# A change to a kernel

A Trainium2 kernel in raw Bass. Each change is traced through the code before it is run; then its result is given, and at the end why.

## The inputs

The reference program's inputs, by name, type and shape:

~~~text
x: float32 [3125, 128]
src: int32 [103125]
dst: int32 [103125]
edge_attr_10: float32 [103125, 10]
edge_attr_4: float32 [103125, 4]
edge_weight: float32 [103125]
node_vec1: float32 [3125, 1]
L0_gnn_W_neigh1: float32 [128, 128]
L0_gnn_b_neigh1: float32 [128]
L0_gnn_W_self1: float32 [128, 128]
L0_gnn_b_self1: float32 [128]
L0_gnn_W_neigh2: float32 [128, 128]
L0_gnn_b_neigh2: float32 [128]
L0_gnn_W_self2: float32 [128, 128]
L0_gnn_b_self2: float32 [128]
L1_gnn_W1: float32 [128, 128]
L1_gnn_b1: float32 [128]
L1_gnn_W2: float32 [128, 64]
L1_gnn_b2: float32 [64]
L1_gnn_W3: float32 [64, 128]
L1_gnn_b3: float32 [128]
L1_gnn_W4: float32 [128, 128]
L1_gnn_b4: float32 [128]
L2_gnn_W_fc1: float32 [10, 100]
L2_gnn_W_fc2: float32 [100, 128]
L2_gnn_W_sc0: float32 [32, 32]
L2_gnn_W_sc1: float32 [32, 32]
L2_gnn_W_l1_0: float32 [32, 32]
L2_gnn_W_l1_1: float32 [32, 32]
L2_gnn_W_l2_0: float32 [64, 32]
L2_gnn_W_l2_1: float32 [64, 32]
L2_gnn_W_alpha: float32 [64, 1]
L3_gnn_ip_w1: float32 [128, 256]
L3_gnn_ip_b1: float32 [256]
L3_gnn_ip_ln_w: float32 [256]
L3_gnn_ip_ln_b: float32 [256]
L3_gnn_ip_w2: float32 [256, 128]
L3_gnn_ip_b2: float32 [128]
L3_gnn_pn_w: float32 [128]
L3_gnn_pn_b: float32 [128]
L3_gnn_ta_w1: float32 [1, 128]
L3_gnn_ta_b1: float32 [128]
L3_gnn_ta_ln_w: float32 [128]
L3_gnn_ta_ln_b: float32 [128]
L3_gnn_ta_w2: float32 [128, 128]
L3_gnn_ta_b2: float32 [128]
L3_gnn_g1_w: float32 [128, 128]
L3_gnn_g1_att_src: float32 [4, 32]
L3_gnn_g1_att_dst: float32 [4, 32]
L3_gnn_g1_ew: float32 [128, 128]
L3_gnn_g1_att_edge: float32 [4, 32]
L3_gnn_g1_b: float32 [128]
L3_gnn_g2_w: float32 [128, 128]
L3_gnn_g2_att_src: float32 [4, 32]
L3_gnn_g2_att_dst: float32 [4, 32]
L3_gnn_g2_ew: float32 [128, 128]
L3_gnn_g2_att_edge: float32 [4, 32]
L3_gnn_g2_b: float32 [128]
L3_gnn_n1_w: float32 [128]
L3_gnn_n1_b: float32 [128]
L3_gnn_n2_w: float32 [128]
L3_gnn_n2_b: float32 [128]
~~~

## The kernel

This version passes the check below. Parts that the changes do not touch are left out, as marked.

~~~python
from contextlib import ExitStack
import numpy as np
import concourse.bass as bass
# ... lines 4 to 9 stand in the diff
P = 128
N = 3125
E = 103125
D = 128
MUL = 32
HEADS = 4
C = D // HEADS
BUCKETS = -(-N // P)
NP = BUCKETS * P
TILES = -(-E // P)
EP = TILES * P
RUN = TILES
ITEMS = TILES + BUCKETS - 1
RING = 16
TURNS = -(-ITEMS // RING)
ITEMS_RUN = TURNS * RING
IBLK = -(-ITEMS_RUN // P)
IPAD = IBLK * P
# ... lines 28 to 30 left out
BIG = 1e30
FAR = float(1 << 20)
LN_EPS = 1e-5
CHUNKS = [(c, min(c + 512, NP)) for c in range(0, NP, 512)]
# ... lines 35 to 40 stand in the diff
        "lnbb", "ipb2", "pnw", "pnb", "tab2", "g1b", "g2b", "n1w", "n1b", "n2w", "n2b"]
def gnn_kernel(nc, io, out):
    with ExitStack() as ctx:
        def sb(name, shape, dt=F32):
            return ctx.enter_context(nc.sbuf_tensor(name, shape, dt))
        sems = {}
        def S(name):
            if name not in sems:
                sems[name] = ctx.enter_context(nc.semaphore(name))
            return sems[name]
        def dram(name, shape, dt=F32):
            return nc.dram_tensor(name, shape, dt).ap()
        ps = ctx.enter_context(nc.psum_tensor("ps", [P, 8 * 512], F32))
        acc = ps[:, 0:NP]
        side = ps[:, 7 * 512:8 * 512]
        W = sb("weights", [P, len(WEIGHTS) * P])
# ... lines 57 to 59 left out
        ident = w["ident"]
        wfc1 = sb("wfc1", [10, 100])
        att = sb("att", [P, 16])
        attw = sb("attw", [P, 8])
        ones = sb("ones", [P, 2 * P])
# ... lines 65 to 73 stand in the diff
        dloc = sb("dloc", [P, IPAD])
        srcI = sb("srcI", [P, IPAD], I32)
        src_scan = sb("src_scan", [P, RUN], I32)
# ... lines 77 to 84 stand in the diff
            return node[:, i * BUCKETS:(i + k) * BUCKETS]
        nodeid, cnt, rowptr, nextptr, deg, invdeg, has, dinv = (nd(i) for i in range(8))
        a8, aeloop8 = nd(8, 8), nd(16, 8)
        nodei = sb("nodei", [P, 3 * BUCKETS], I32)
        rowsel, end_i, start_i = (nodei[:, i * BUCKETS:(i + 1) * BUCKETS] for i in range(3))
        gat = sb("gat", [P, 24 * BUCKETS])
# ... lines 91 to 96 stand in the diff
        keepT = sb("keepT", [8, 2 * P])
        carry = hot[0:8, 0:P + 1]
# ... lines 99 to 113 stand in the diff
        pen_keep = big[:, 6 * SLOT:6 * SLOT + RUN]
# ... lines 115 to 119 left out
        sh_rows = edge[:, 0:IBLK * 512]
        shT = edge[:, 3 * NP:3 * NP + 4 * IPAD]
        after = 3 * NP + 4 * IPAD
# ... lines 123 to 128 left out
        edgew = rows[:, 0:4 * D]
# ... lines 130 to 141 stand in the diff
        def _(sp):
            def load(dst, src, sem="loads"):
                sp.dma_start(dst, src).then_inc(S(sem), 16)
# ... lines 145 to 148 left out
            load(V[:], io["vectors"])
# ... lines 150 to 156 stand in the diff
            sp.dma_start(rp_d[NP:NP + P].rearrange("(p b) -> p b", p=P), small[:, 0:1]).then_inc(S("rp_out"), 16)
# ... lines 158 to 162 left out
            for r in range(2):
                sp.dma_start(item_d[r].rearrange("(c p) -> p c", p=P),
                             item_i[:, r * IBLK:(r + 1) * IBLK]).then_inc(S("item_out"), 16)
# ... lines 166 to 168 left out
            sp.wait_ge(S("slots_free"), 1)
# ... lines 170 to 192 stand in the diff
            load(edgew[:, 2 * D:4 * D], io["att_edge"].to_broadcast([P, 2 * D]), "ew_in")
# ... lines 194 to 206 left out
            for g in range(2):
# ... lines 208 to 214 stand in the diff
                sp.wait_ge(S("run8_out"), 16)
# ... lines 216 to 225 left out
        def _(pool):
            pool.iota(iota[:], [[1, P]], base=0, channel_multiplier=0,
                      allow_small_or_imprecise_dtypes=True).then_inc(S("iotas"), 1)
            pool.iota(nodeid, [[P, BUCKETS]], base=0, channel_multiplier=1,
# ... lines 230 to 235 stand in the diff
            for b in range(BUCKETS):
                gather(G[2][:, b * P:(b + 1) * P].bitcast(I32), io["dst_rows"], rowsel[:, b:b + 1], "ptr_rows")
            pool.wait_ge(S("items_ready"), 1)
            for c in range(IBLK):
# ... lines 240 to 259 stand in the diff
                pool.wait_ge(S("asrc_out"), 16 * (g + 1))
# ... lines 261 to 275 left out
                pool.wait_ge(S("p_out"), 16 * (g + 1))
# ... lines 277 to 284 stand in the diff
                for a, b in CHUNKS:
                    for k, (wt, x) in enumerate(pairs):
                        last = pe.matmul(ps[:, a:b], wt, x[:, a:b], start=(k == 0), stop=(k == len(pairs) - 1))
                last.then_inc(S(sem), 1)
            def turn(x, sem):
                for b in range(BUCKETS):
                    last = pe.transpose(ps[:, b * P:(b + 1) * P], x[:, b * P:(b + 1) * P], ident)
                last.then_inc(S(sem), 1)
# ... lines 293 to 299 left out
            def norm(xs, n):
                avg = ones[:, 0:P] if len(xs) == 1 else ones[:, P:2 * P]
                dense([(avg, x) for x, _ in xs], "norm_mean")
                pe.wait_ge(S("norm_sq"), n)
                dense([(avg, q) for _, q in xs], "norm_var")
            def small_turn(n, k):
                pe.wait_ge(S("scan_last"), n)
# ... lines 307 to 327 stand in the diff
            pe.wait_ge(S("item_f32"), 1)
            for k in range(2):
                for c in range(IBLK):
                    last = pe.transpose(ps[:, k * 1024 + c * P:k * 1024 + (c + 1) * P],
# ... lines 332 to 370 stand in the diff
            def edge_w(i, k, u):
# ... lines 372 to 399 left out
            for u in range(3):
# ... lines 401 to 407 stand in the diff
            pe.wait_ge(S("layer_done"), 3)
            pe.matmul(side[:, 0:2], ones[:, 0:P], small[:, 16:18], start=True, stop=True).then_inc(S("tw_mean"), 1)
            pe.wait_ge(S("tw_sqs"), 1)
            pe.matmul(side[:, 8:11], ones[:, 0:P], small[:, 22:25], start=True, stop=True).then_inc(S("tw_moments"), 1)
# ... lines 412 to 464 left out
            for g in range(2):
# ... lines 466 to 468 left out
                for b in range(BUCKETS):
                    last = pe.matmul(side[:, b * 8:(b + 1) * 8], G[1][:, b * P:(b + 1) * P], att[:, 8 * g:8 * g + 8],
                                     start=True, stop=True, skip_group_check=True)
                last.then_inc(S("a8_ps"), 1)
                turn(G[1], "rowsT")
                pe.wait_ge(S("a8"), g + 1)
                small_turn(2 + 3 * g, 4)
# ... lines 476 to 485 stand in the diff
                norm([(G[0], G[2])], 6 + g)
            pe.wait_ge(S("norm_in"), 7)
            norm([(G[0], G[2])], 8)
            pe.wait_ge(S("layer_done"), 4)
            turn(G[0], "outT")
        @block.scalar
        def _(act):
            def norm(xs, n):
                act.wait_ge(S("norm_cent"), n)
                for x, q in xs:
                    last = nc.scalar.activation(q, x, ACT.Square)
                last.then_inc(S("norm_sq"), 1)
                act.wait_ge(S("norm_var"), n)
                nc.scalar.activation(xs[0][1], acc, ACT.Sqrt, bias=eps[:]).then_inc(S("norm_std"), 1)
            def rows_out(n):
                act.wait_ge(S("rowsT"), n)
                if n > 1:
                    act.wait_ge(S("table_out"), 16 * (n - 1))
# ... lines 504 to 522 stand in the diff
                    act.wait_ge(S("hid_ps"), i * RING + (u + RING + 1))
                    act.wait_ge(S("w_ps"), i * RING + (u + 1))
                    nc.scalar.activation(hid_ring[:, (u % 4) * P:(u % 4 + 1) * P],
                                         ps[0:100, (u % 2) * 512:(u % 2) * 512 + P], ACT.Silu,
                                         scale=float(1 / np.sqrt(10.0))).then_inc(S("silu"), 1)
# ... lines 528 to 530 left out
            act.sem_inc(S("tw_tanh"), 2)
            with act.Fori(0, ZTURNS) as i:
                for q in range(TW_STEPS):
                    act.wait_ge(S("tw2"), i * TW_STEPS + (q + TW_STEPS + 1))
                    act.wait_ge(S("tw3"), i + 1)
# ... lines 536 to 551 stand in the diff
                nc.scalar.activation(z, z, ACT.Exp).then_inc(S("prob"), 1)
                norm([(G[0], G[2])], 6 + g)
                act.wait_ge(S("elu_min"), g + 1)
# ... lines 555 to 561 stand in the diff
            vec = nc.vector
            count = [0]
            def link(ins):
                count[0] += 1
                ins.then_inc(S("dve_link"), 1)
                dve.wait_ge(S("dve_link"), count[0])
            def wide(a, k):
                return a.unsqueeze(2).to_broadcast([P, a.shape[1], k])
# ... lines 570 to 575 stand in the diff
            link(vec.memset(small[:, 0:1], float(E)))
# ... lines 577 to 609 left out
            vec.reciprocal(dinv, dinv).then_inc(S("nodevec_ready"), 1)
            th = thresh[:, 0:BUCKETS - 1]
            link(vec.tensor_copy(thresh_i[:], th))
# ... lines 613 to 618 stand in the diff
                                   wide(item_n, BUCKETS - 1), ALU.is_lt))
# ... lines 620 to 623 left out
            vec.tensor_copy(item_i[:, IBLK:2 * IBLK], item_t).then_inc(S("items_ready"), 1)
# ... lines 625 to 629 left out
            vec.tensor_tensor(cut(G[3][:, 0:IPAD], P), cut(G[3][:, 0:IPAD], P), wide(item_off, P),
                              ALU.subtract).then_inc(S("item_f32"), 1)
            dve.wait_ge(S("item_f32"), 1)
# ... lines 633 to 672 stand in the diff
                            weigh(i, i * RING + (u - HALF), u - HALF)
                        elif not first:
# ... lines 675 to 681 stand in the diff
                with dve.Fori(1, TURNS) as i:
                    turn_(i, False)
                for u in range(HALF):
                    weigh(TURNS - 1, TURNS * RING + u - HALF, u + HALF)
                passed(m)
            def norm(xs, n):
                dve.wait_ge(S("norm_mean"), n)
                for x, q in xs:
                    last = vec.tensor_tensor(x, x, acc, ALU.subtract)
                last.then_inc(S("norm_cent"), 1)
                dve.wait_ge(S("norm_std"), n)
# ... lines 693 to 725 stand in the diff
                y0, y1 = row[:, 0:MUL], cut(row[:, MUL:P], MUL)
# ... lines 727 to 730 left out
                tmp = mul_tmp[:, (u % 2) * 160:(u % 2 + 1) * 160]
# ... lines 732 to 738 stand in the diff
# ... lines 739 to 747 left out
            def add_up(i, k, u):
# ... lines 749 to 753 left out
                vec.tensor_tensor(dst, dst, cut(ps[:, o:o + 256], P), ALU.add).then_inc(S("summed"), 1)
# ... lines 755 to 761 stand in the diff
                        if not last:
# ... lines 763 to 765 left out
            dve.sem_inc(S("msg"), 2)
# ... lines 767 to 772 left out
            for u in range(HALF + 2):
# ... lines 774 to 787 stand in the diff
            w1b1, lnw = small[:, 20:22], small[:, 18:19]
            link(vec.tensor_tensor(w1b1, small[:, 16:18], side[:, 0:2], ALU.subtract))
            vec.tensor_tensor(small[:, 22:24], w1b1, w1b1[:, 0:1].to_broadcast([P, 2]), ALU.mult)
            vec.tensor_tensor(small[:, 24:25], w1b1[:, 1:2], w1b1[:, 1:2], ALU.mult).then_inc(S("tw_sqs"), 1)
# ... lines 792 to 852 left out
            for h in range(8):
                last = vec.tensor_tensor_scan(fill_v[:, :, h], keep[:], ae_v[:, :, h], 0.0, ALU.mult, ALU.add)
            link(last)
            across(fill_v, 8, False, ALU.mult, ALU.add, 0.0).then_inc(S("run8"), 1)
# ... lines 857 to 863 stand in the diff
            link(vec.tensor_copy(G[3], G[5]))
            vec.tensor_scalar(G[0], G[0], 0.0, 10.0, ALU.max, ALU.min).then_inc(S("gat_in"), 1)
            dve.wait_ge(S("aeloop_rows"), 16 * BUCKETS)
            link(vec.tensor_tensor(cut(aeloop8, 8), cut(aeloop8, 8), wide(invdeg, 8), ALU.mult))
            link(vec.tensor_tensor(cut(aeloop8, 8), cut(aeloop8, 8), wide(has, 8), ALU.mult))
            for g in range(2):
# ... lines 870 to 931 left out
# ... lines 932 to 938 stand in the diff
                dve.wait_ge(S("gatT"), g + 1)
                link(vec.scalar_tensor_tensor(G[0], acc, v[f"g{g + 1}b"], G[0], ALU.add, ALU.add))
                vec.tensor_scalar(G[0], G[0], 10.0, -10.0, ALU.min, ALU.max).then_inc(S("norm_in"), 1)
# ... lines 942 to 952 left out
            vec.tensor_tensor(G[0], G[0], G[3], ALU.add).then_inc(S("norm_in"), 1)
            norm([(G[0], G[2])], 8)
            dve.sem_inc(S("layer_done"), 1)
def layouts(x):
    def pad(a, *shape):
        out = np.zeros(shape, a.dtype)
        out[tuple(slice(0, n) for n in a.shape)] = a
        return out
# ... lines 961 to 973 left out
    split = [MUL + MUL * c + u for c in range(3)]
# ... lines 975 to 1006 left out
    for g in range(2):
        for j, name in enumerate(("src", "dst")):
# ... lines 1009 to 1015 stand in the diff
        "ea4_rows": pad(x["edge_attr_4"], EP, 4).reshape(TILES, 4 * P),
# ... lines 1017 to 1031 left out
    io = {k: nc.dram_tensor(f"in_{k}", a.shape, mybir.dt.from_np(a.dtype), kind="ExternalInput").ap()
          for k, a in arrays.items()}
# ... lines 1034 to 1037 left out
~~~

## The check

Each version is built for the chip and then run in the instruction-level simulator with its race detector on. The run must end, and the outputs must be finite and agree with the reference within bounds. A version can fail by a data race, a semaphore race, a deadlock, NaN or inf, wrong values, a read of memory that it has not written, or a refusal by the build. The simulator fills memory that was never written with NaN and refuses most reads of bytes that still belong to an earlier tile. The race detector takes semaphore waits and drains, with what follows from them, as order. Queue order serves between TensorE's matmuls and transposes, except in the row-tile case below; on another engine it does not order a compute instruction's write after an earlier compute instruction's read, whatever the distance. It also counts as data races, when nothing orders them, two engines on one PSUM bank and 32-partition quadrant, reads included; two matmuls from different row tiles of one tiling mode into one bank and quadrant; and two Pool instructions in which different Q7 cores both read or both write the same 16 partitions, the cores being counted from each operand's start partition. A wait on an engine's compute instruction covers its earlier compute instructions. Most reads of SBUF or PSUM bytes last written under another tensor's name are refused, padding included.

## Change 1, to the kernel above

~~~diff
--- before.py
+++ after.py
@@ -4,6 +4,9 @@
 from concourse import mybir
 F32 = mybir.dt.float32
 I32 = mybir.dt.int32
+BF16 = mybir.dt.bfloat16
+F16 = mybir.dt.float16
+F8 = mybir.dt.float8e4
 ALU = mybir.AluOpType
 ACT = mybir.ActivationFunctionType
 AX = mybir.AxisListType.X
@@ -35,6 +38,13 @@
 TW_COLS = 416
 TW_STEPS = ZR * P // TW_COLS
 SLOT = 3232
+MID = NP // 2
+GROUP = 4
+CRING = 4
+MOST = 15
+CSPLIT = NP // 2
+PASSES = 6
+COUNTS = BUCKETS * NP // 4
 WEIGHTS = ["wn1", "ws1", "wn2", "ws2", "gcn0", "gcn1", "gcn2", "gcn3", "wy", "wsc", "wl2a", "wl2b",
            "walpha", "wfc2", "ipw1a", "ipw1b", "ipw2a", "ipw2b", "taw2", "gw0", "gw1", "ident"]
 VECS = ["bn1", "bs1", "bn2", "bs2", "gb0", "gb1", "gb2", "gb3", "ipb1a", "ipb1b", "lnwa", "lnwb", "lnba",
@@ -65,9 +75,10 @@
         zeros = sb("zeros", [1, P])
         iota = sb("iota", [P, P])
         eps = sb("eps", [P, 1])
-        big = sb("big", [P, 7 * SLOT])
+        mem = sb("mem", [P, 7 * SLOT + 20 * RUN])
+        big = mem[:, 0:7 * SLOT]
         G = [big[:, i * SLOT:i * SLOT + NP] for i in range(7)]
-        edge = sb("edge", [P, 20 * RUN])
+        edge = mem[:, 7 * SLOT:7 * SLOT + 20 * RUN]
         fillw = edge[:, 0:8 * RUN]
         ae = edge[:, 8 * RUN:16 * RUN]
         z = edge[:, 16 * RUN:20 * RUN]
@@ -77,8 +88,9 @@
         keep = sb("keep", [P, RUN])
         still = sb("still", [P, RUN])
         bk_row = sb("bk_row", [1, IPAD], I32)
-        rows = sb("rows", [P, RING * P])
-        hot = sb("hot", [P, RING * P])
+        rings = sb("rings", [P, 2 * RING * P])
+        rows = rings[:, 0:RING * P]
+        hot = rings[:, RING * P:2 * RING * P]
         idx_ring = sb("idx_ring", [P, 2 * ZR], I32)
         node = sb("node", [P, 24 * BUCKETS])
         def nd(i, k=1):
@@ -91,6 +103,8 @@
         zmax, sseg, ploop, rs = (gat[:, 4 * i * BUCKETS:4 * (i + 1) * BUCKETS] for i in range(4))
         am = gat[:, 16 * BUCKETS:24 * BUCKETS]
         small = sb("small", [P, 48])
+        over = gat[:, 0:BUCKETS + 1]
+        flag = sb("flag", [1, 1], I32)
         item_f, thresh = rows[:, 0:8 * IBLK], rows[:, P:P + BUCKETS]
         item_i = sb("item_i", [P, 2 * IBLK], I32)
         thresh_i = sb("thresh_i", [P, BUCKETS - 1], I32)
@@ -99,15 +113,27 @@
         carry_in = sb("carry_in", [P, 8])
         rp_d = dram("rp_d", [NP + P])
         item_d = dram("item_d", [2, IPAD], I32)
+        alt_tab = dram("alt_tab", [NP, D])
         nodevec_d = dram("nodevec_d", [2, NP])
-        tabs = [io["x_rows"]] + [dram(f"tab{i}", [NP, D]) for i in range(1, 9)]
+        tabs = [dram(f"tab{i}", [NP, D]) for i in range(3)]
         seg_d = dram("seg_d", [EP, 8])
         run8_d = dram("run8_d", [EP, 8])
         run4_d = [dram(f"run4_{i}", [EP, 4]) for i in range(4)]
         p_d = [dram(f"p_{i}", [EP, 4]) for i in range(2)]
         asrc_d = [dram(f"asrc_{i}", [NP, 4]) for i in range(2)]
         tw_d = dram("tw_d", [3, EP])
-        invdeg_bc, dinv_bc, attr_bc = G[0], G[1], G[1]
+        deg_bc, xT, attr_bc = G[0], G[1], G[5]
+        parts16 = [mem[:, 4 * SLOT + i * CSPLIT:4 * SLOT + (i + 1) * CSPLIT].bitcast(BF16) for i in range(3)]
+        rest = rings[:, 0:NP]
+        counts = mem[:, 7 * SLOT + 20 * RUN - COUNTS:7 * SLOT + 20 * RUN].bitcast(F8) \
+            .rearrange("p (s d) -> p s d", s=BUCKETS)
+        assert 4 * SLOT + 3 * CSPLIT <= 7 * SLOT + 20 * RUN - COUNTS
+        src_hot = mem[:, 2 * SLOT:2 * SLOT + CRING * CSPLIT].bitcast(BF16)
+        dst_hot = hot[:, 0:CRING * P // 2].bitcast(BF16)
+        node_iota = G[5]
+        node_iota16 = G[4][:, 0:CSPLIT].bitcast(F16)
+        src_f = G[4][:, CSPLIT:CSPLIT + IPAD]
+        over_junk = G[5][:, 0:CSPLIT].bitcast(BF16)
         tw_ring = big[0:3, 0:2 * ZR * P]
         tw_act, tw_th = G[2][:, 0:ZR * P], G[3][:, 0:ZR * P]
         run = big[:, 5 * SLOT:5 * SLOT + 4 * RUN]
@@ -130,12 +156,15 @@
         z_v, run_v = (a.rearrange("p (j h) -> p j h", h=4) for a in (z, run))
         fill_v, ae_v = (a.rearrange("p (j h) -> p j h", h=8) for a in (fillw, ae))
         t_time, t_tr, t_r, t_one, t_std, t_var = (fillw[:, i * RUN:(i + 1) * RUN] for i in range(6))
-        LOADS = 7
+        LOADS = 6
         HALF = RING // 2
         INV, INV2 = float(1 / np.sqrt(MUL)), float(1 / np.sqrt(2 * MUL))
         def hold(eng, sem, val):
             eng.wait_ge(sem, val)
             eng.sem_inc(S("holds"), 1)
+        def alt_flag(eng):
+            eng.wait_ge(S("flag"), 1)
+            return eng.value_load(flag[0:1, 0:1], min_val=0, max_val=1)
         ctx.enter_context(nc.allow_non_contiguous_dma(reason="small node-major arrays"))
         block = ctx.enter_context(nc.Block())
         @block.sync
@@ -150,7 +179,6 @@
             load(src_scan[:], io["src_rows"].rearrange("t e -> (t e)").rearrange("(p j) -> p j", p=P))
             load(wfc1[:], io["wfc1"])
             load(att[:], io["att"])
-            load(G[5], io["xT"])
             load(small[:, 16:20], io["ta_cols"])
             sp.wait_ge(S("rowptr_ready"), 1)
             sp.dma_start(rp_d[0:NP].rearrange("(b p) -> p b", p=P), rowptr).then_inc(S("rp_out"), 16)
@@ -170,23 +198,35 @@
             sp.dma_start(nodevec_d[0].rearrange("(b p) -> p b", p=P), invdeg).then_inc(S("nodevec_out"), 16)
             sp.dma_start(nodevec_d[1].rearrange("(b p) -> p b", p=P), dinv).then_inc(S("nodevec_out"), 16)
             sp.wait_ge(S("nodevec_out"), 32)
-            load(invdeg_bc, nodevec_d[0:1, :].to_broadcast([P, NP]), "nodevec_in")
-            load(dinv_bc, nodevec_d[1:2, :].to_broadcast([P, NP]), "nodevec_in")
+            load(deg_bc, nodevec_d[0:1, :].to_broadcast([P, NP]), "nodevec_in")
+            load(xT, io["xT"], "x_in")
             def store_table(i):
                 sp.wait_ge(S("table_rows"), i)
-                sp.dma_start(tabs[i].rearrange("(b p) f -> p b f", p=P),
+                sp.dma_start(tabs[i - 1].rearrange("(b p) f -> p b f", p=P),
                              G[4].rearrange("p (b f) -> p b f", f=D)).then_inc(S("table_out"), 16)
-            for i in range(1, 6):
-                store_table(i)
+            def alt_table(n):
+                sp.wait_ge(S("y"), n + 1)
+                sp.dma_start(alt_tab.rearrange("(b p) f -> p b f", p=P),
+                             G[2].rearrange("p (b f) -> p b f", f=D)).then_inc(S("alt_table_out"), 16)
+            alt = alt_flag(sp)
+            for n in range(2):
+                with sp.If(alt > 0):
+                    alt_table(n)
+            sp.wait_ge(S("agg"), 2)
+            load(deg_bc, nodevec_d[1:2, :].to_broadcast([P, NP]), "nodevec_in")
+            for n in range(2, PASSES):
+                with sp.If(alt > 0):
+                    alt_table(n)
             sp.wait_ge(S("layer_done"), 2)
+            load(deg_bc, nodevec_d[0:1, :].to_broadcast([P, NP]), "nodevec_in")
             load(attr_bc, io["attr"].to_broadcast([P, NP]), "attr_in")
-            store_table(6)
+            store_table(1)
             with sp.Fori(0, TURNS) as i:
                 for u in range(RING):
                     t = sp.value_load(item_d[1:2, bass.ds(i * RING + u, 1)], min_val=0, max_val=TILES - 1)
                     sp.wait_ge(S("hid_ps"), i * RING + (u + 1))
                     sp.dma_start(ea_ring[:, u * P:(u + 1) * P],
-                                 io["ea10T"][:, bass.ds(t * P, P)]).then_inc(S(f"ea_in{u}"), 16)
+                                 io["ea10T"][:, bass.ds(t * P, P)]).then_inc(S(f"ea_in{u // 4}"), 16)
             sp.wait_ge(S("layer_done"), 3)
             load(t_time, io["ew_jp"].rearrange("(p j) -> p j", p=P), "ew_in")
             load(edgew[:, 0:2 * D], io["edgew"], "ew_in")
@@ -208,7 +248,7 @@
                 sp.wait_ge(S("a8"), g + 1)
                 sp.dma_start(asrc_d[g].rearrange("(b p) h -> p b h", p=P),
                              a8.rearrange("p (b h) -> p b h", h=8)[:, :, 0:4]).then_inc(S("asrc_out"), 16)
-                store_table(7 + g)
+                store_table(2 + g)
                 sp.wait_ge(S("runmax"), g + 1)
                 sp.dma_start(run4_d[2 * g].rearrange("(p j) h -> p (j h)", p=P), run).then_inc(S("runmax_out"), 16)
                 sp.wait_ge(S("seg_out"), 16 * BUCKETS * (g + 1))
@@ -230,6 +270,8 @@
                       allow_small_or_imprecise_dtypes=True).then_inc(S("iotas"), 1)
             pool.iota(item_f[:, 0:IBLK], [[P, IBLK]], base=0, channel_multiplier=1,
                       allow_small_or_imprecise_dtypes=True).then_inc(S("iotas"), 1)
+            pool.iota(node_iota, [[1, NP]], base=-MID, channel_multiplier=0,
+                      allow_small_or_imprecise_dtypes=True).then_inc(S("node_iota"), 1)
             def gather(dst, table, index, sem):
                 pool.indirect_dma_start(dst, None, table, bass.IndirectOffsetOnAxis(index, 0)).then_inc(S(sem), 16)
             pool.wait_ge(S("rowsel_ready"), 1)
@@ -240,20 +282,25 @@
                 ix = item_i[:, IBLK + c:IBLK + c + 1]
                 gather(G[3][:, c * P:(c + 1) * P].bitcast(I32), io["dst_rows"], ix, "item_rows")
                 gather(G[4][:, c * P:(c + 1) * P].bitcast(I32), io["src_rows"], ix, "item_rows")
-                gather(sh_rows[:, c * 512:(c + 1) * 512], io["ea4_rows"], ix, "sh_rows")
-            def gather_pass(n, table):
+            def gather_pass(n, table, pre=""):
                 with pool.Fori(0, TURNS) as i:
                     for u in range(RING):
                         if u % HALF == 0:
-                            hold(pool, S("idx_ready"), i * 2 + (2 * n * TURNS + u // HALF + 1))
-                        gather(rows[:, u * P:(u + 1) * P], table, idx_ring[:, u:u + 1], f"row_in{u}")
+                            hold(pool, S(pre + "idx_ready"), i * 2 + (2 * n * TURNS + u // HALF + 1))
+                        gather(rows[:, u * P:(u + 1) * P], table, idx_ring[:, u:u + 1], f"{pre}row_in{u // GROUP}")
             def node_gather(dst, table, sem, width):
                 for b in range(BUCKETS):
                     gather(dst[:, b * width:(b + 1) * width], table, end_i[:, b:b + 1], sem)
-            for n in range(7):
-                if n:
-                    pool.wait_ge(S("table_out"), 16 * n)
-                gather_pass(n, tabs[n])
+            alt = alt_flag(pool)
+            for n in range(PASSES):
+                with pool.If(alt > 0):
+                    pool.wait_ge(S("alt_table_out"), 16 * (n + 1))
+                    gather_pass(n, alt_tab, "alt_")
+            pool.wait_ge(S("layer_done"), 2)
+            for c in range(IBLK):
+                gather(sh_rows[:, c * 512:(c + 1) * 512], io["ea4_rows"], item_i[:, IBLK + c:IBLK + c + 1], "sh_rows")
+            pool.wait_ge(S("table_out"), 16)
+            gather_pass(0, tabs[0])
             pool.wait_ge(S("run8_out"), 16)
             node_gather(aeloop8, run8_d, "aeloop_rows", 8)
             for g in range(2):
@@ -277,8 +324,8 @@
                 for c in range(IBLK):
                     gather(prob_rows[:, c * 512:(c + 1) * 512], p_d[g].rearrange("(t e) h -> t (e h)", e=P),
                            item_i[:, IBLK + c:IBLK + c + 1], "prob_rows")
-                pool.wait_ge(S("table_out"), 16 * (7 + g))
-                gather_pass(7 + g, tabs[7 + g])
+                pool.wait_ge(S("table_out"), 16 * (2 + g))
+                gather_pass(1 + g, tabs[1 + g])
         @block.tensor
         def _(pe):
             def dense(pairs, sem):
@@ -307,21 +354,49 @@
                 pe.transpose(side[0:k, 0:P], small[:, 32:32 + k], ident).then_inc(S("scan_lastT"), 1)
                 pe.wait_ge(S("scan_carry"), n)
                 pe.transpose(side[:, 256:256 + k], carry[0:k, 0:P], ident[0:k, 0:k]).then_inc(S("scan_carryT"), 1)
-            def gather_pass(n, m, by_node=False):
-                for k in range(7):
-                    pe.matmul(ps[:, k * 512:(k + 1) * 512], zeros[:], W[0:1, 0:512], start=True, stop=False,
-                              skip_group_check=True)
+            def gather_pass(n, m, by_node=False, pre=""):
+                clear()
                 with pe.Fori(0, TURNS) as i:
                     for u in range(RING):
                         b = pe.value_load(bk_row[0:1, bass.ds(i * RING + u, 1)], min_val=0, max_val=BUCKETS - 1)
-                        if not by_node:
-                            pe.wait_ge(S(f"row_in{u}"), i * 16 + 16 * (n * TURNS + 1))
-                        pe.wait_ge(S("item_ready"), i * RING + (m * ITEMS_RUN + u + 1))
+                        if not by_node and u % GROUP == 0:
+                            pe.wait_ge(S(f"{pre}row_in{u // GROUP}"), i * (16 * GROUP) + 16 * GROUP * (n * TURNS + 1))
+                        pe.wait_ge(S(pre + "item_ready"), i * RING + (m * ITEMS_RUN + u + 1))
                         one, row = hot[:, u * P:(u + 1) * P], rows[:, u * P:(u + 1) * P]
                         lhs, rhs = (one, row) if by_node else (row, one)
                         pe.matmul(ps[:, bass.ds(b * P, P)], lhs, rhs, start=False, stop=False,
-                                  skip_group_check=True).then_inc(S("item_done"), 1)
+                                  skip_group_check=True).then_inc(S(pre + "item_done"), 1)
+            def clear():
+                for k in range(7):
+                    last = pe.matmul(ps[:, k * 512:(k + 1) * 512], zeros[:], W[0:1, 0:512], start=True, stop=False,
+                                     skip_group_check=True)
+                return last
+            def count_edges():
+                clear()
+                with pe.Fori(0, ITEMS_RUN // CRING) as i:
+                    for u in range(CRING):
+                        b = pe.value_load(bk_row[0:1, bass.ds(i * CRING + u, 1)], min_val=0, max_val=BUCKETS - 1)
+                        pe.wait_ge(S("count_zeroed"), b + 1)
+                        pe.wait_ge(S("count_ready"), i * CRING + (u + 1))
+                        for k in range(BUCKETS):
+                            last = pe.matmul(ps[:, k * P:(k + 1) * P], src_hot[:, u * NP + k * P:u * NP + (k + 1) * P],
+                                             dst_hot[:, u * P:(u + 1) * P], start=False, stop=False,
+                                             skip_group_check=True)
+                        last.then_inc(S("count_done"), 1)
+            def sum_rows(n, alt):
+                with pe.If(alt > 0):
+                    pe.wait_ge(S("y"), n + 1)
+                    gather_pass(n, n, pre="alt_")
+                with pe.Else():
+                    for part, sem in ((0, "high_part"), (1, "middle_part"), (2, "low_part")):
+                        pe.wait_ge(S(sem), n + 1)
+                        for k in range(BUCKETS):
+                            for a, b in CHUNKS:
+                                pe.matmul(ps[:, a:b], parts16[part][:, k * P:(k + 1) * P], counts[:, k, a:b],
+                                          start=(part == 0 and k == 0), stop=False, skip_group_check=True)
             pe.sem_inc(S("item_done"), RING)
+            pe.sem_inc(S("alt_item_done"), RING)
+            pe.sem_inc(S("count_done"), CRING)
             pe.wait_ge(S("loads"), 16 * LOADS)
             pe.wait_ge(S("keep_last"), 1)
             pe.transpose(side[0:8, 0:P], small[:, 32:40], ident).then_inc(S("keepT_ps"), 1)
@@ -332,39 +407,49 @@
                                         G[3 + k][:, c * P:(c + 1) * P], ident)
             last.then_inc(S("itemsT"), 1)
             pe.wait_ge(S("itemsT_used"), 1)
+            pe.wait_ge(S("item_in"), 16)
+            count_edges()
+            pe.wait_ge(S("over"), 1)
+            pe.matmul(side[:, 0:1], ones[:, 0:P], over[:, BUCKETS:BUCKETS + 1], start=True, stop=True).then_inc(S("over_ps"), 1)
+            alt = alt_flag(pe)
+            pe.wait_ge(S("x_in"), 16)
+            for n in range(2):
+                turn(G[3] if n else xT, "y_ps")
+                sum_rows(n, alt)
+                pe.matmul(ps[:, 0:8], zeros[:], W[0:1, 0:8], start=False, stop=True,
+                          skip_group_check=True).then_inc(S("agg_ps"), 1)
+                pe.wait_ge(S("agg"), n + 1)
+                dense([(w[f"wn{n + 1}"], G[2]), (w[f"ws{n + 1}"], G[3] if n else xT)], "lin")
+                if n == 0:
+                    pe.wait_ge(S("hid"), 1)
+            pe.wait_ge(S("norm_in"), 1)
+            norm([(xT, G[2])], 1)
+            for k in range(4):
+                pe.wait_ge(S("conv_in"), k + 1)
+                for b in range(BUCKETS):
+                    last = pe.matmul(ps[:, b * P:(b + 1) * P], (G[3] if k else xT)[:, b * P:(b + 1) * P], w[f"gcn{k}"],
+                                     start=True, stop=True, skip_group_check=True)
+                last.then_inc(S("y_ps"), 1)
+                sum_rows(2 + k, alt)
+                for b in range(BUCKETS):
+                    last = pe.matmul(ps[:, b * P:(b + 1) * P], G[2][:, b * P:(b + 1) * P], ident, start=False,
+                                     stop=(b == BUCKETS - 1), skip_group_check=True)
+                last.then_inc(S("agg_ps"), 1)
+            pe.wait_ge(S("norm_in"), 2)
+            norm([(xT, G[2])], 2)
+            pe.wait_ge(S("conv_in"), 5)
+            dense([(w["wsc"], xT)], "lin")
+            pe.wait_ge(S("scaled"), 1)
+            dense([(w["wy"], xT)], "lin")
+            pe.wait_ge(S("scaled"), 2)
+            turn(G[2], "rowsT")
+            pe.wait_ge(S("table_rows"), 1)
             pe.wait_ge(S("sh_rows"), 16 * IBLK)
             item_turn(sh_rows, "shT_ps")
             pe.wait_ge(S("shT"), 1)
-            pe.wait_ge(S("item_in"), 16)
-            gather_pass(0, 0)
-            pe.wait_ge(S("agg"), 1)
-            dense([(w["wn1"], G[2]), (w["ws1"], G[5])], "lin")
-            pe.wait_ge(S("hid"), 1)
-            turn(G[3], "rowsT")
-            pe.wait_ge(S("table_rows"), 1)
-            gather_pass(1, 1)
-            pe.wait_ge(S("agg"), 2)
-            dense([(w["wn2"], G[2]), (w["ws2"], G[3])], "lin")
-            pe.wait_ge(S("norm_in"), 1)
-            norm([(G[5], G[2])], 1)
-            for k in range(4):
-                pe.wait_ge(S("conv_in"), k + 1)
-                dense([(w[f"gcn{k}"], G[3] if k else G[5])], "lin")
-                pe.wait_ge(S("scaled"), k + 1)
-                turn(G[2], "rowsT")
-                pe.wait_ge(S("table_rows"), 2 + k)
-                gather_pass(2 + k, 2 + k)
-            pe.wait_ge(S("norm_in"), 2)
-            norm([(G[5], G[2])], 2)
-            pe.wait_ge(S("conv_in"), 5)
-            dense([(w["wsc"], G[5])], "lin")
-            pe.wait_ge(S("scaled"), 5)
-            dense([(w["wy"], G[5])], "lin")
-            pe.wait_ge(S("scaled"), 6)
-            turn(G[2], "rowsT")
-            pe.wait_ge(S("table_rows"), 6)
             def hidden(i, k, u):
-                pe.wait_ge(S(f"ea_in{u}"), i * 16 + 16)
+                if u % 4 == 0:
+                    pe.wait_ge(S(f"ea_in{u // 4}"), i * 64 + 64)
                 pe.wait_ge(S("silu"), k + 1)
                 pe.matmul(ps[0:100, (u % 2) * 512:(u % 2) * 512 + P], wfc1[:], ea_ring[:, u * P:(u + 1) * P],
                           start=True, stop=True).then_inc(S("hid_ps"), 1)
@@ -401,7 +486,7 @@
                 item_step(TURNS, u, [x for x in parts if x[1] > u])
             pe.wait_ge(S("agg"), 3)
             dense([(w["walpha"], accA)], "lin")
-            pe.wait_ge(S("scaled"), 7)
+            pe.wait_ge(S("scaled"), 3)
             dense([(w["wl2a"], accA), (w["wl2b"], accB)], "lin")
             pe.wait_ge(S("norm_in"), 3)
             norm([(G[5], G[2])], 3)
@@ -476,10 +561,10 @@
                 small_turn(3 + 3 * g, 8)
                 small_turn(4 + 3 * g, 4)
                 pe.wait_ge(S("prob_rows"), 16 * IBLK * (g + 1))
-                pe.wait_ge(S("table_rows"), 7 + g)
+                pe.wait_ge(S("table_rows"), 2 + g)
                 item_turn(prob_rows, "pT_ps")
                 pe.wait_ge(S("pT"), g + 1)
-                gather_pass(7 + g, 6 + g, by_node=True)
+                gather_pass(1 + g, g, by_node=True)
                 pe.wait_ge(S("gat_rows"), g + 1)
                 turn(G[2], "gatT")
                 pe.wait_ge(S("norm_in"), 5 + g)
@@ -504,19 +589,49 @@
                 nc.scalar.copy(G[4], acc).then_inc(S("table_rows"), 1)
             act.wait_ge(S("deg"), 1)
             nc.scalar.activation(dinv, deg, ACT.Sqrt, bias=1.0).then_inc(S("sqrt_deg"), 1)
+            act.sem_inc(S("count_zeroed"), 1)
+            act.wait_ge(S("items_ready"), 1)
+            for b in range(BUCKETS):
+                if b < BUCKETS - 1:
+                    last_item = act.value_load(thresh_i[0:1, b:b + 1], min_val=0, max_val=ITEMS)
+                    hold(act, S("count_done"), last_item + (CRING + 1))
+                else:
+                    act.wait_ge(S("count_done"), ITEMS_RUN + CRING)
+                column = counts[:, :, b * P:(b + 1) * P]
+                nc.scalar.activation(column, acc.rearrange("p (s d) -> p s d", d=P), ACT.Copy,
+                                     saturate=True).then_inc(S("count_copied"), 1)
+                act.wait_ge(S("count_copied"), b + 1)
+                nc.scalar.activation(acc, acc, ACT.Copy, scale=0.0).then_inc(S("count_zeroed"), 1)
+                if b:
+                    act.wait_ge(S("over_seen"), b)
+                nc.scalar.activation(over_junk.rearrange("p (s d) -> p s d", d=P), column, ACT.Relu, bias=small[:, 1:2],
+                                     accum_out=over[:, b:b + 1]).then_inc(S("over_seen"), 1)
+            alt = alt_flag(act)
+            def split(n):
+                with act.If(alt > 0):
+                    act.sem_inc(S("holds"), 1)
+                with act.Else():
+                    act.wait_ge(S("y"), n + 1)
+                    nc.scalar.copy(parts16[0], G[2]).then_inc(S("high_part"), 1)
+                    act.wait_ge(S("rest"), n + 1)
+                    nc.scalar.copy(parts16[1], rest).then_inc(S("middle_part"), 1)
             act.wait_ge(S("bias"), 1)
-            act.wait_ge(S("lin"), 1)
-            nc.scalar.activation(G[3], acc, ACT.Relu, bias=v["bn1"]).then_inc(S("hid"), 1)
-            rows_out(1)
-            norm([(G[5], G[2])], 1)
+            for n in range(2):
+                act.wait_ge(S("y_ps"), n + 1)
+                nc.scalar.copy(G[2], acc).then_inc(S("y"), 1)
+                split(n)
+                if n == 0:
+                    act.wait_ge(S("lin"), 1)
+                    nc.scalar.activation(G[3], acc, ACT.Relu, bias=v["bn1"]).then_inc(S("hid"), 1)
+            norm([(xT, G[2])], 1)
             for k in range(4):
-                rows_out(2 + k)
+                split(2 + k)
                 if k < 3:
                     act.wait_ge(S("agg_conv"), k + 1)
                     nc.scalar.activation(G[3], G[2], ACT.Identity if k == 1 else ACT.Relu,
                                          bias=v[f"gb{k}"]).then_inc(S("conv_in"), 1)
-            norm([(G[5], G[2])], 2)
-            rows_out(6)
+            norm([(xT, G[2])], 2)
+            rows_out(1)
             act.sem_inc(S("silu"), 2)
             with act.Fori(0, TURNS) as i:
                 for u in range(RING):
@@ -536,16 +651,16 @@
                     nc.scalar.activation(tw_th[:, q * TW_COLS:(q + 1) * TW_COLS],
                                          ps[:, (2 + q % 2) * 512:(2 + q % 2) * 512 + TW_COLS],
                                          ACT.Tanh, bias=v["tab2"]).then_inc(S("tw_tanh"), 1)
-            act.wait_ge(S("lin"), 11)
+            act.wait_ge(S("lin"), 7)
             nc.scalar.activation(G[0], acc, ACT.Relu, bias=v["ipb1a"]).then_inc(S("ip_hid"), 1)
-            act.wait_ge(S("lin"), 12)
+            act.wait_ge(S("lin"), 8)
             nc.scalar.activation(G[1], acc, ACT.Relu, bias=v["ipb1b"]).then_inc(S("ip_hid"), 1)
             norm([(G[0], G[2]), (G[1], G[3])], 4)
             norm([(G[0], G[2])], 5)
             for g in range(2):
-                act.wait_ge(S("lin"), 14 + g)
+                act.wait_ge(S("lin"), 10 + g)
                 nc.scalar.copy(G[1], acc).then_inc(S("gat_hT"), 1)
-                rows_out(7 + g)
+                rows_out(2 + g)
                 act.wait_ge(S("lp"), g + 1)
                 nc.scalar.activation(ploop, ploop, ACT.Exp).then_inc(S("ploop"), 1)
                 act.wait_ge(S("alpha"), g + 1)
@@ -555,7 +670,7 @@
                 nc.scalar.activation(G[2], G[2], ACT.Exp).then_inc(S("elu_exp"), 1)
             norm([(G[0], G[2])], 8)
             act.wait_ge(S("outT"), 1)
-            act.wait_ge(S("table_out"), 16 * 8)
+            act.wait_ge(S("table_out"), 16 * 3)
             nc.scalar.copy(G[4], acc).then_inc(S("out_rows"), 1)
         @block.vector
         def _(dve):
@@ -570,6 +685,7 @@
             def cut(a, k):
                 return a.rearrange("p (a b) -> p a b", b=k)
             vec.memset(zeros[:], 0.0)
+            vec.memset(small[:, 1:2], -float(MOST))
             vec.memset(ones[:, 0:P], 1.0 / P)
             vec.memset(ones[:, P:2 * P], 0.5 / P)
             vec.memset(eps[:], LN_EPS)
@@ -613,6 +729,7 @@
             link(vec.tensor_scalar(thresh_i[:], thresh_i[:], 7, None, ALU.arith_shift_right))
             link(vec.tensor_copy(th, thresh_i[:]))
             link(vec.tensor_tensor(th, th, iota[:, 0:BUCKETS - 1], ALU.add))
+            link(vec.tensor_copy(thresh_i[:], th))
             item_n, item_b, item_t, item_off = (item_f[:, i * IBLK:(i + 1) * IBLK] for i in range(4))
             past = cut(hot[:, 0:IBLK * (BUCKETS - 1)], BUCKETS - 1)
             link(vec.tensor_tensor(past, th.unsqueeze(1).to_broadcast([P, IBLK, BUCKETS - 1]),
@@ -633,40 +750,61 @@
             dve.sem_inc(S("slots_free"), 1)
             dve.wait_ge(S("itemsT"), 1)
             vec.tensor_copy(dloc[:], ps[:, 0:IPAD])
+            vec.tensor_scalar(src_f, ps[:, 1024:1024 + IPAD], float(MID), None, ALU.subtract)
             vec.tensor_copy(srcI[:], ps[:, 1024:1024 + IPAD]).then_inc(S("itemsT_used"), 1)
+            dve.wait_ge(S("itemsT_used"), 1)
+            dve.wait_ge(S("node_iota"), 1)
+            link(vec.tensor_copy(node_iota16, node_iota))
+            with dve.Fori(0, ITEMS_RUN // CRING) as i:
+                for u in range(CRING):
+                    dve.wait_ge(S("count_done"), i * CRING + (u + 1))
+                    vec.tensor_scalar(src_hot[:, u * NP:(u + 1) * NP], node_iota16,
+                                      src_f[:, bass.ds(i * CRING + u, 1)], None, ALU.is_equal)
+                    vec.tensor_scalar(dst_hot[:, u * P:(u + 1) * P], iota[:], dloc[:, bass.ds(i * CRING + u, 1)], None,
+                                      ALU.is_equal).then_inc(S("count_ready"), 1)
+            dve.wait_ge(S("over_seen"), BUCKETS)
+            vec.tensor_reduce(over[:, BUCKETS:BUCKETS + 1], over[:, 0:BUCKETS], AX, ALU.add).then_inc(S("over"), 1)
+            dve.wait_ge(S("over_ps"), 1)
+            vec.tensor_scalar(flag[:], side[0:1, 0:1], 0.0, None, ALU.is_gt).then_inc(S("flag"), 1)
+            alt = alt_flag(dve)
             def item_columns(dst, sem, n):
                 vec.tensor_copy(dst.rearrange("p (c k h) -> p c h k", c=IBLK, h=4),
                                 ps[:, 0:4 * IPAD].rearrange("p (c h k) -> p c h k", c=IBLK, h=4)).then_inc(S(sem), 1)
                 dve.wait_ge(S(sem), n)
-            dve.wait_ge(S("shT_ps"), 1)
-            item_columns(shT, "shT", 1)
             dve.wait_ge(S("loads"), 16 * LOADS)
             link(vec.tensor_scalar(w["wfc2"], w["wfc2"], 0.1, None, ALU.mult))
             link(vec.tensor_scalar(w["wfc2"][:, MUL:2 * MUL], w["wfc2"][:, MUL:2 * MUL], float(1 / np.sqrt(3.0)),
                                    None, ALU.mult))
             link(vec.tensor_tensor(v["bn2"], v["bn2"], v["bs2"], ALU.add))
             vec.tensor_tensor(v["bn1"], v["bn1"], v["bs1"], ALU.add).then_inc(S("bias"), 1)
-            def indices(n, i, u):
-                vec.tensor_copy(idx_ring[:, u:u + HALF], srcI[:, bass.ds(i * RING + u, HALF)]).then_inc(S("idx_ready"), 1)
+            def indices(i, u, pre=""):
+                vec.tensor_copy(idx_ring[:, u:u + HALF],
+                                srcI[:, bass.ds(i * RING + u, HALF)]).then_inc(S(pre + "idx_ready"), 1)
             def one_hot(i, u):
                 return vec.tensor_scalar(hot[:, u * P:(u + 1) * P], iota[:], dloc[:, bass.ds(i * RING + u, 1)], None,
                                          ALU.is_equal)
             def passed(m):
                 dve.wait_ge(S("item_done"), RING + (m + 1) * ITEMS_RUN)
-            def gather_pass(n, m):
-                with dve.Fori(0, TURNS) as i:
-                    for u in range(RING):
-                        if u % HALF == 0:
-                            hold(dve, S("item_done"), i * RING + (m * ITEMS_RUN + u + HALF))
-                            indices(n, i, u)
-                        one_hot(i, u).then_inc(S("item_ready"), 1)
-                passed(m)
+            def sum_rows(n):
+                with dve.If(alt > 0):
+                    with dve.Fori(0, TURNS) as i:
+                        for u in range(RING):
+                            if u % HALF == 0:
+                                hold(dve, S("alt_item_done"), i * RING + (n * ITEMS_RUN + u + HALF))
+                                indices(i, u, "alt_")
+                            one_hot(i, u).then_inc(S("alt_item_ready"), 1)
+                with dve.Else():
+                    dve.wait_ge(S("high_part"), n + 1)
+                    vec.tensor_tensor(rest, G[2], parts16[0], ALU.subtract).then_inc(S("rest"), 1)
+                    dve.wait_ge(S("middle_part"), n + 1)
+                    vec.tensor_tensor(parts16[2], rest, parts16[1], ALU.subtract).then_inc(S("low_part"), 1)
+                dve.wait_ge(S("agg_ps"), n + 1)
             def weighted_pass(n, m):
                 def turn_(i, first):
                     for u in range(RING + (HALF if i is TURNS else 0)):
                         if i is not TURNS and u % HALF == 0:
                             hold(dve, S("item_done"), i * RING + (m * ITEMS_RUN + u + HALF))
-                            indices(n, i, u)
+                            indices(i, u)
                         if i is not TURNS:
                             one_hot(i, u)
                         if u >= HALF:
@@ -675,7 +813,8 @@
                             weigh(i - 1, i * RING + (u - HALF), u + HALF)
                 def weigh(i, k, u):
                     row = rows[:, u * P:(u + 1) * P]
-                    dve.wait_ge(S(f"row_in{u}"), i * 16 + 16 * (n * TURNS + 1))
+                    if u % GROUP == 0:
+                        dve.wait_ge(S(f"row_in{u // GROUP}"), i * (16 * GROUP) + 16 * GROUP * (n * TURNS + 1))
                     vec.tensor_tensor(cut(row, C), cut(row, C), wide(pT[:, bass.ds(k * 4, 4)], C),
                                       ALU.mult).then_inc(S("item_ready"), 1)
                 turn_(0, True)
@@ -693,33 +832,34 @@
                 link(vec.reciprocal(xs[0][1], xs[0][1]))
                 for x, q in xs:
                     link(vec.tensor_tensor(x, x, xs[0][1], ALU.mult))
-            gather_pass(0, 0)
-            dve.wait_ge(S("nodevec_in"), 32)
-            vec.tensor_tensor(G[2], acc, invdeg_bc, ALU.mult).then_inc(S("agg"), 1)
-            gather_pass(1, 1)
-            vec.tensor_tensor(G[2], acc, invdeg_bc, ALU.mult).then_inc(S("agg"), 1)
+            dve.wait_ge(S("nodevec_in"), 16)
+            for n in range(2):
+                sum_rows(n)
+                vec.tensor_tensor(G[2], acc, deg_bc, ALU.mult).then_inc(S("agg"), 1)
             dve.wait_ge(S("lin"), 2)
-            vec.scalar_tensor_tensor(G[5], acc, v["bn2"], G[5], ALU.add, ALU.add).then_inc(S("norm_in"), 1)
-            norm([(G[5], G[2])], 1)
+            vec.scalar_tensor_tensor(xT, acc, v["bn2"], xT, ALU.add, ALU.add).then_inc(S("norm_in"), 1)
+            norm([(xT, G[2])], 1)
             dve.sem_inc(S("layer_done"), 1)
             dve.sem_inc(S("conv_in"), 1)
+            dve.wait_ge(S("nodevec_in"), 32)
             for k in range(4):
-                dve.wait_ge(S("lin"), 3 + k)
-                vec.tensor_tensor(G[2], acc, dinv_bc, ALU.mult).then_inc(S("scaled"), 1)
-                dve.wait_ge(S("scaled"), k + 1)
-                gather_pass(2 + k, 2 + k)
-                link(vec.tensor_tensor(G[2], acc, G[2], ALU.add))
-                vec.tensor_tensor(G[2], G[2], dinv_bc, ALU.mult).then_inc(S("agg_conv"), 1)
+                dve.wait_ge(S("y_ps"), 3 + k)
+                vec.tensor_tensor(cut(G[2], P), cut(acc, P), wide(dinv, P), ALU.mult).then_inc(S("y"), 1)
+                sum_rows(2 + k)
+                vec.tensor_tensor(G[2], acc, deg_bc, ALU.mult).then_inc(S("agg_conv"), 1)
             dve.wait_ge(S("agg_conv"), 4)
-            vec.scalar_tensor_tensor(G[5], G[2], v["gb3"], G[5], ALU.add, ALU.add).then_inc(S("norm_in"), 1)
-            norm([(G[5], G[2])], 2)
+            vec.scalar_tensor_tensor(xT, G[2], v["gb3"], xT, ALU.add, ALU.add).then_inc(S("norm_in"), 1)
+            norm([(xT, G[2])], 2)
             dve.sem_inc(S("layer_done"), 1)
             dve.sem_inc(S("conv_in"), 1)
+            dve.wait_ge(S("nodevec_in"), 48)
             dve.wait_ge(S("attr_in"), 16)
-            dve.wait_ge(S("lin"), 7)
+            dve.wait_ge(S("lin"), 3)
             vec.scalar_tensor_tensor(scT, acc, INV, attr_bc, ALU.mult, ALU.mult).then_inc(S("scaled"), 1)
-            dve.wait_ge(S("lin"), 8)
+            dve.wait_ge(S("lin"), 4)
             vec.scalar_tensor_tensor(G[2], acc, INV, attr_bc, ALU.mult, ALU.mult).then_inc(S("scaled"), 1)
+            dve.wait_ge(S("shT_ps"), 1)
+            item_columns(shT, "shT", 1)
             link(vec.memset(accAB, 0.0))
             def messages(i, k, u):
                 row = rows[:, u * P:(u + 1) * P]
@@ -732,7 +872,8 @@
                 dot, t01, d = cut(tmp[:, 0:96], MUL), tmp[:, 96:128], tmp[:, 128:160]
                 sh0 = shT[:, bass.ds(k * 4, 1)]
                 sh1 = wide(shT[:, bass.ds(k * 4 + 1, 3)], MUL)
-                dve.wait_ge(S(f"row_in{u}"), i * 16 + 16 * (6 * TURNS + 1))
+                if u % GROUP == 0:
+                    dve.wait_ge(S(f"row_in{u // GROUP}"), i * (16 * GROUP) + 16 * GROUP)
                 vec.tensor_tensor(dot, y1, sh1, ALU.mult).then_inc(S("prod"), 1)
                 dve.wait_ge(S("w_ps"), k + 5)
                 vec.tensor_tensor(t01, w01, y0, ALU.mult).then_inc(S("prod"), 1)
@@ -755,7 +896,7 @@
             def l2_step(i, u, first=False, last=False):
                 if not last:
                     if u % HALF == 0:
-                        indices(6, i, u)
+                        indices(i, u)
                     one_hot(i, u)
                 for part, lag in ((messages, HALF), (add_up, HALF + 2)):
                     if u >= lag:
@@ -774,14 +915,14 @@
                 l2_step(TURNS, u, last=True)
             dve.wait_ge(S("summed"), ITEMS_RUN + 4)
             vec.tensor_tensor(accAB.rearrange("p (h n) -> p h n", h=2), accAB.rearrange("p (h n) -> p h n", h=2),
-                              invdeg_bc.unsqueeze(1).to_broadcast([P, 2, NP]), ALU.mult).then_inc(S("agg"), 1)
-            dve.wait_ge(S("lin"), 9)
+                              deg_bc.unsqueeze(1).to_broadcast([P, 2, NP]), ALU.mult).then_inc(S("agg"), 1)
+            dve.wait_ge(S("lin"), 5)
             vec.scalar_tensor_tensor(G[2], acc, INV2, attr_bc, ALU.mult, ALU.mult).then_inc(S("scaled"), 1)
-            dve.wait_ge(S("lin"), 10)
+            dve.wait_ge(S("lin"), 6)
             link(vec.scalar_tensor_tensor(G[3], acc, INV2, attr_bc, ALU.mult, ALU.mult))
             link(vec.tensor_tensor(G[3], G[3], G[2], ALU.mult))
             link(vec.tensor_tensor(G[3], G[3], scT, ALU.add))
-            vec.tensor_tensor(G[5], G[5], G[3], ALU.add).then_inc(S("norm_in"), 1)
+            vec.tensor_tensor(G[5], xT, G[3], ALU.add).then_inc(S("norm_in"), 1)
             norm([(G[5], G[2])], 3)
             dve.sem_inc(S("layer_done"), 1)
             dve.wait_ge(S("tw_mean"), 1)
@@ -857,7 +998,7 @@
             norm([(G[0], G[2]), (G[1], G[3])], 4)
             vec.tensor_scalar(G[0], G[0], v["lnwa"], v["lnba"], ALU.mult, ALU.add)
             vec.tensor_scalar(G[1], G[1], v["lnwb"], v["lnbb"], ALU.mult, ALU.add).then_inc(S("ip_norm"), 1)
-            dve.wait_ge(S("lin"), 13)
+            dve.wait_ge(S("lin"), 9)
             vec.tensor_scalar(G[0], acc, v["ipb2"], None, ALU.add).then_inc(S("norm_in"), 1)
             norm([(G[0], G[2])], 5)
             link(vec.tensor_scalar(G[0], G[0], v["pnw"], v["pnb"], ALU.mult, ALU.add))
@@ -932,7 +1073,7 @@
                 link(vec.reciprocal(rs, sseg))
                 dve.wait_ge(S("pT_ps"), g + 1)
                 item_columns(pT, "pT", g + 1)
-                weighted_pass(7 + g, 6 + g)
+                weighted_pass(1 + g, g)
                 link(vec.tensor_tensor(cut(G[2], C), cut(G[4], C), wide(ploop, C), ALU.mult))
                 link(vec.tensor_tensor(G[2], G[2], acc, ALU.add))
                 vec.tensor_tensor(cut(G[2], C), cut(G[2], C), wide(rs, C), ALU.mult).then_inc(S("gat_rows"), 1)
@@ -1009,7 +1150,6 @@
             for h in range(HEADS):
                 att[h * C:(h + 1) * C, 8 * g + 4 * j + h] = x[f"L3_gnn_g{g + 1}_att_{name}"][h]
     return {
-        "x_rows": pad(x["x"], NP, D),
         "xT": pad(x["x"], NP, D).T,
         "dst_ext": dst, "dst_rows": dst[1:].reshape(TILES, P), "dst_first": dst[1::P],
         "src_rows": src.reshape(TILES, P),
~~~

### Trace

1. Hunks in order.
- Adds BF16, F16, F8 and the constants MID=1600, GROUP=4, CRING=4, MOST=15, CSPLIT=1600, PASSES=6, COUNTS=20000.
- `big` and `edge` become views of `mem`; `rows` and `hot` become views of `rings`.
- Adds `over` (in `gat`), `flag`, `alt_tab`, `parts16`, `rest`, `counts`, `src_hot`, `dst_hot`, `node_iota`, `node_iota16`, `src_f`, `over_junk`. `tabs` has 3 entries. `deg_bc, xT, attr_bc = G[0], G[1], G[5]`.
- LOADS goes from 7 to 6; adds `alt_flag`.
- SP: xT load on `x_in`, three `deg_bc` loads, `store_table` uses `tabs[i - 1]`, `ea_in` grouped by 4, `store_table(2 + g)`.
- Pool: `node_iota`, `row_in` grouped by 4, alt passes, `sh_rows` gathers moved, tables 0 and `1 + g`.
- PE: `count_edges`, `sum_rows`, new layer sequence, renumbered waits.
- ACT: count copy loop, `split`, renumbered waits.
- DVE: one-hot count loop, `flag`, `sum_rows`, grouped waits, renumbered waits.
- `layouts` drops `x_rows`.

2. Sizes. BUCKETS=25, NP=3200, TILES=806, ITEMS=830, TURNS=52, ITEMS_RUN=832, IBLK=7, IPAD=896. `mem` has 22624+16120=38744 columns, the sum of the old two tensors, and `rings` likewise. Growth is `flag` alone. `counts` starts at 18744; the assert is 12928+4800=17728 <= 18744 and holds. `src_hot` covers 6464..12864 (G[2], G[3]). `node_iota16` and `src_f` lie in G[4], at 12928..15424. `over_junk` covers 16160..17760, below `counts`. `rest` is `rings[:, 0:3200]`, within 4096.

3. Table index. `store_table(i)` writes `tabs[i - 1]`. The calls are 1, 2, 3, so they write tabs[0], tabs[1], tabs[2]. Pool reads tabs[0] after `table_out` 16, tabs[1] after 32, tabs[2] after 48. Writer and reader agree in all three. `rows_out(1)`, `rows_out(2 + g)` and the final wait `16 * 3` match three stores.

4. `lin` and `scaled`. PE `dense(..., "lin")`: two SAGE layers give 1 and 2, wsc 3, wy 4, walpha 5, wl2 6. DVE waits 2, 3, 4, 5, 6; ACT waits 1, 7, 8, 10+g; DVE 9. Each later value is the old one minus the 4 removed gcn dense calls. `scaled` loses four increments, so 5, 6, 7 become 1, 2, 3, as printed.

5. Does a grouped DMA semaphore pass early? The Trainium skill, page "DMA: Bandwidth & Descriptors", says that only the full count shows that data has landed, and that later DMAs sharing a semaphore can fill a count early. `row_in{u // 4}`: four gathers per turn add 64. `weigh` waits `i*64 + 64*(n*TURNS+1)`: pass n=1, i=0 gives 3392 = 52*64 + 64; i=51 gives 6656. `messages` waits 64 at i=0. The next turn's gathers into the group need `idx_ready` of the next turn. In `turn_`, slots 0..7 of turn i are weighed at u=8..15 of turn i, before `indices` of turn i+1, u=0. Slots 8..15 are weighed at u=0..7 of turn i+1, before `indices` at u=8. `l2_step` has lag HALF and the same order. No later gather is in flight at the wait.

6. `ea_in{u // 4}`. SP waits `hid_ps >= i*16 + u + 1` before each load. PE waits `i*64 + 64` at u%4==0. ACT's wait `i*RING + u + RING + 1` implies a pre-increment of 16, whose line is left out. With it, load (i+1,u) needs PE's `hidden(i,u)`, which follows PE's group wait at u=4g. Loads of turn i need only matmuls of turn i-1, so all four can be issued and no cycle forms. The order of `hidden` against the other PE steps is left out.

7. Count loop, semaphores. `count_done` starts at 4. DVE item k waits k+1, meaning item k-4 is done, and that item is the last reader of slot k%4. PE waits `count_ready` k+1, whose increment covers the earlier `src_hot` write. ACT bucket b waits `last_item + 5`, so items 0..last_item are done. `item_b` counts thresholds with `th < item_n`, so item th[b] is still in bucket b or lower and th[b]+1 is past it. PE's item of bucket b+1 waits `count_zeroed >= b+2`: the pre-increment plus b+1 zeroings. The last bucket waits 836 = 4+832. If padding items carried a smaller bucket, they would meet an old wait; the lines that set `item_b` are left out.

8. PSUM in the count loop. `clear()` follows `itemsT_used`, which covers DVE's reads of banks 0..3. It sets bits over banks 0..6 with zeros. ACT reads and zeroes `acc` only when PE has finished bucket b and, except after the last bucket, is blocked on `count_zeroed`. The Trainium skill, page "PSUM — Partial Sum Buffer", says ScalarE writes leave the written-bits alone, and a zero seed is safe in either state. The zeroing waits on `count_copied`, which also orders the Relu's read of `column`. `over_junk` rewrites wait `over_seen`.

9. First writers. `node_iota` (G[5]) is written by Pool at the start; the old xT load into G[5] is gone. Other early users of G[5] would be in lines left out. DVE reads it after `node_iota` 1. ACT overwrites it as `over_junk` after `count_done`, which follows `count_ready` and the linked copy. `src_f` overwrites G[4] after `itemsT`, the end of PE's reads. `src_hot` overwrites G[2], G[3] after the same wait. `dst_hot` overlaps `past` and `carry`; many linked DVE waits lie between for `past`. `small[:, 1:2]` is covered by `items_ready`. `thresh_i` is rewritten after a linked read, and ACT loads it after `items_ready`.

10. Split passes. n=0: `turn` follows `flag`, hence all `over_seen` and the last zeroing. ACT copies `acc` to G[2] (`y` 1), waits `y`, writes parts16[0]. DVE writes `rest` after `high_part`; ACT reads it after `rest`; DVE writes parts16[2] after `middle_part`. PE's first `start=True` matmul follows `high_part`, hence ACT's read of `acc`. Each chunk is one bank, started once. DVE overwrites G[2] after `agg_ps`, which follows `low_part`. n=1: `turn(G[3])` follows `hid`. Rewrites of parts16 follow `y_ps`, after the previous matmuls.

11. Conv k. DVE writes G[2] after `y_ps` 3+k, which follows `conv_in`, ACT's read of G[2]. For k=0, `conv_in` comes from `dve.sem_inc` after linked instructions. The identity matmul transposes y and adds the self loop, with bits already set. PE's next write to `acc` follows `conv_in`, hence `agg_conv`. `deg_bc` is reloaded after `agg` 2 and `layer_done` 2, and DVE waits 16, 32, 48 with one load in flight each time. `attr_bc` and `sh_rows` overwrite parts16 and `counts` after `layer_done` 2.

12. Values and operands. fp16 holds -1600..1599 exactly; e4m3 holds counts to 16, and larger ones raise `flag`. With about 0.01 edges per node pair, the Else branch runs. Three bf16 parts carry about 24 bits. The matmul of bf16 `parts16` against fp8 `counts` mixes dtypes; whether that is allowed, the Trainium skill does not say. The same holds for `saturate=True`. `scT`, `accAB` and `ea_ring` are defined in lines left out, so their overlap with xT in G[1] is open.

13. Weighing. No printed line yields a certain fault. The riskiest new access is ACT's zeroing of `acc` between PE's accumulations, closed by `hold(act, S("count_done"), last_item + (CRING + 1))` and `pe.wait_ge(S("count_zeroed"), b + 1)`. Remaining risk lies in the grouped semaphores, the mixed-dtype matmul and unseen aliases. The forecast is a pass.

Verdict before the run: it passes the check (chance of passing: 62 in 100).

### Result

The version passed the check.

## Why change 1 passed

A near version failed with a data race:

~~~text
PsumBankConflict: PSUM bank conflict (core 0): DVE READ(ps) and the earlier PE WRITE(ps) both use PSUM bank 0, partitions 0-31, and nothing orders them: the earlier instruction is PE instruction #21367 and engine DVE is only synchronized with PE instructions through #20848.
Prior Instruction I-3381 :  PE Matmult out=[dt.float32@ps_set:[[4096, 128], [1, 512]]] in=[dt.float8e4@mem_set+151776:[[154976, 128], [1, 512]], dt.bfloat16@mem_set+35328:[[77488, 128], [1, 128]]] start_tensor_calc=False stop_tensor_calc=False tile_size=(128, 128) tile_position=(0, 0) 
[cut]
~~~

From that version to this one (the hunks that bear on the fault; 6 others are left out):

~~~diff
--- before.py
+++ after.py
@@ -419,5 +417,6 @@
                 turn(G[3] if n else xT, "y_ps")
                 sum_rows(n, alt)
-                pe.sem_inc(S("agg_ps"), 1)
+                pe.matmul(ps[:, 0:8], zeros[:], W[0:1, 0:8], start=False, stop=True,
+                          skip_group_check=True).then_inc(S("agg_ps"), 1)
                 pe.wait_ge(S("agg"), n + 1)
                 dense([(w[f"wn{n + 1}"], G[2]), (w[f"ws{n + 1}"], G[3] if n else xT)], "lin")
~~~

The weak place is DVE's read of `acc` after `sum_rows` in the `for n in range(2)` loop, since the matmuls of the `pe.Else()` branch carry no increment. The line that holds it is `pe.matmul(ps[:, 0:8], zeros[:], W[0:1, 0:8], start=False, stop=True, ...).then_inc(S("agg_ps"), 1)`. It adds zeros, and DVE's wait on `agg_ps` covers it and all earlier matmuls.

The rule comes from the Trainium skill, page "PSUM — Partial Sum Buffer": an increment made by the sequencer fires once earlier instructions are dispatched, an increment attached to a matmul fires on completion, and matmuls complete in program order. The message agrees with it.

The near version had `pe.sem_inc(S("agg_ps"), 1)` there. The bf16 offset 35328 is 2·16128 + 24·128, so it is `parts16[2]` at k=24. The fp8 offset 151776 is 4·18744 + 24·3200, so it is `counts[:, 24, 0:512]`. That is the last write to bank 0, matmul 519 of 525, and 21367 − 20848 = 519. DVE was thus ordered only up to the instruction before `sum_rows`. The unordered read is likely `vec.tensor_tensor(G[2], acc, deg_bc, ALU.mult)`.

In the conv passes, `agg_ps` rides the last identity matmul. The original kernel waited on `item_done`, which its matmuls incremented.

The trace in hindsight. Step 11 is false in one detail: after the last conv (k=3) PE's next write to `acc` follows `norm_in` 2, not `conv_in`; that wait also follows `agg_conv`, so its conclusion holds. Steps 3 to 11 decided the forecast by matching counts and waits, but they missed the real risk. Step 10 used `agg_ps` only as something that "follows `low_part`" and did not check that its increment rides a matmul. Step 13 ranked ACT's zeroing of `acc` as the riskiest access instead.

Steps 6, 7, 9 and 12 rested partly on left-out lines: the `hid_ps` pre-increment, the lines that set `item_b`, early users of G[5], and aliases of xT. The pass settles these for the build and the simulator, along with the bf16-by-fp8 matmul, `saturate=True` and the grouped semaphores. It settles nothing for the chip. The `alt > 0` branches were likely not run.

To carry over. When a change replaces matmuls that each incremented a semaphore with a block that increments none, check that the semaphore releasing the PSUM reader is attached to the block's last matmul, a later matmul or an explicit drain, not raised by a `pe.sem_inc` with no covering wait or drain before it.
